# A change to a kernel

A Trainium2 kernel in raw Bass. Each change is traced through the code before it is run; then its result is given, and at the end why.

## The inputs

From the reference program:

~~~python
kernel_name = 'mk_conv_attn_hybrid_d2_conv_nchw256_r4_4fe627'
~~~

The reference program's inputs, by name, type and shape:

~~~text
x: float32 [4, 64, 16, 16]
L0_conv_wq: float32 [8, 64]
L0_conv_bq: float32 [8]
L0_conv_wk: float32 [8, 64]
L0_conv_bk: float32 [8]
L0_conv_wv: float32 [8, 64]
L0_conv_bv: float32 [8]
L0_conv_wo: float32 [64, 8]
L0_conv_bo: float32 [64]
L1_attn_Wcq: float32 [64, 24]
L1_attn_q_norm_w: float32 [24]
L1_attn_Wq_nope: float32 [24, 512]
L1_attn_Wq_rope: float32 [24, 256]
L1_attn_Wckv: float32 [64, 32]
L1_attn_kv_norm_w: float32 [32]
L1_attn_Wk_nope: float32 [32, 512]
L1_attn_Wv: float32 [32, 512]
L1_attn_Wk_rope: float32 [64, 16]
L1_attn_W_imp: float32 [64, 1]
L1_attn_Wsel_k: float32 [64, 768]
L1_attn_Wsel_v: float32 [64, 512]
L1_attn_Wwin_k: float32 [64, 768]
L1_attn_Wwin_v: float32 [64, 512]
L1_attn_Wgate: float32 [64, 3]
L1_attn_Wproj: float32 [512, 64]
L1_ffn_U_i: float32 [64, 64]
L1_ffn_V_i: float32 [64, 64]
L1_ffn_b_i: float32 [64]
L1_ffn_U_f: float32 [64, 64]
L1_ffn_V_f: float32 [64, 64]
L1_ffn_b_f: float32 [64]
L1_ffn_U_c: float32 [64, 64]
L1_ffn_V_c: float32 [64, 64]
L1_ffn_b_c: float32 [64]
L1_ffn_U_o: float32 [64, 64]
L1_ffn_V_o: float32 [64, 64]
L1_ffn_b_o: float32 [64]
~~~

## The kernel

This version passes the check below. Parts that the changes do not touch are left out, as marked.

~~~python
from contextlib import ExitStack
import concourse.bass as bass
from concourse import mybir
F32 = mybir.dt.float32
BF16 = mybir.dt.bfloat16
ALU = mybir.AluOpType
ACT = mybir.ActivationFunctionType
AX = mybir.AxisListType
NB, CH, T = 4, 64, 256
INNER = 8
NH, NOPE, ROPE, VD = 16, 32, 16, 32
HD = NOPE + ROPE
RQ, RKV = 24, 32
WINDOW, KEEP = 32, 128
NP = NH // 2
TB = T // 128
MAXROW, ROPEROW = 32, 48
NGRP = NH // 4
CQ, CKV, IMP, GATE = 0, RQ, RQ + RKV, RQ + RKV + 1
NCAT = GATE + 3
QROW, ONEROW, KROW = CH, CH + RQ, CH + 32
SCALE = float(HD) ** -0.5
FIRST = ("pair", "ident", "wqk", "bqk", "wv2", "wo9", "bv9")
STEPS = 8
QN = 64
NC = T // QN
NW = NC * NB
NG = NW * NP
START = 85
STREAM, ALONE_STREAM, BURST = 1800, 1536, 0
def conv_attn_lstm(nc, d, out):
    with ExitStack() as ctx:
        def sb(name, shape, dt=F32):
            return ctx.enter_context(nc.sbuf_tensor(name, shape, dt))
        def sem(name):
            return ctx.enter_context(nc.semaphore(name))
        K1 = [sb(f"K1{i}", [128, NB, NP, 128]) for i in range(TB)]
        KW = [sb(f"KW{i}", [128, NB, NP, 128]) for i in range(TB)]
        KS = sb("KS", [128, NB, NP, KEEP])
        QB = [sb(f"QB{i}", [128, NB, NP, 2 * QN]) for i in range(2)]
        V1 = [sb(f"V1{i}", [128, NB, NH * VD]) for i in range(TB)]
        VW = [sb(f"VW{i}", [128, NB, NH * VD]) for i in range(TB)]
        VS = sb("VS", [128, NB, NH * VD])
        def room(t):
            dims = "b g n" if len(t.shape) == 4 else "b n"
            flat, used = t[...].rearrange(f"p {dims} -> p ({dims})"), [0]
            def take(*shape):
                n = 1
                for s in shape:
                    n *= s
                at = used[0]
                used[0] += n
                assert used[0] <= flat.shape[1]
                v = flat[:, at:at + n]
                if len(shape) == 2:
                    return v.rearrange("p (a n) -> p a n", n=shape[1])
                if len(shape) == 3:
                    return v.rearrange("p (a k n) -> p a k n", k=shape[1], n=shape[2])
                return v
            return take
        in_k1, in_kw, in_v1, in_vw, in_ks = (room(t) for t in (K1[1], KW[1], V1[1], VW[1], KS))
        cp, cpt = in_k1(NB * TB, T), in_k1(NB * TB, TB, 128)
        xc, yc = in_kw(2, T), in_kw(2, T)
        qc, kc = in_kw(2, T)[0:CH], in_kw(2, T)[0:CH]
# ... lines 65 to 77 left out
        WX, WY, WK = (sb(n, [128, NP, 128]) for n in ("WX", "WY", "WK"))
        WV = sb("WV", [128, NH * VD])
        wsv = WK[0:CH, 0:4, :].rearrange("p g n -> p (g n)")
        krw = WK[0:CH, 4, :]
        CST, KT = sb("CST", [128, 2, T]), sb("KT", [128, T])
        CQT, SQT = CST[:, 0, :], CST[:, 1, :]
        ident16 = sb("ident16", [128, 128], BF16)
        masks16 = sb("masks16", [128, QN + 128], BF16)
        first16 = sb("first16", [128, 2 * QN], BF16)
        idle16 = in_ks(256).bitcast(BF16)
        u_half = sb("u_half", [CH + 1, 3, CH])
        v_half = sb("v_half", [128, 3, CH])
# ... lines 90 to 116 left out
        rab = sb("rab", [128, 2, 2, NB * QN])
        krp = sb("krp", [128, NB, QN])
        nm, den, rec = (sb(n, [128, 4, 3]) for n in ("nm", "den", "rec"))
        E = sb("E", [128, 4, 512])
        xsT = E[0:CH, 0, :].rearrange("p (b n) -> p b n", b=NB)
        ET = sb("ET", [128, 3, 512])
        OT = sb("OT", [128, NGRP * QN])
        xn2T = sb("xn2T", [CH + 1, T, NB])
        x2T = WY[0:CH].rearrange("p g n -> p (g n)").rearrange("p (b n) -> p b n", b=NB)
        hh = sb("hh", [128, 2 * STEPS, NB])
        hs = sb("hs", [CH, 2, STEPS, NB])
        half = sb("half", [CH, STEPS, NB])
        scan = sb("scan", [CH, 56])
        bank = [ctx.enter_context(nc.psum_tensor(f"bank{i}", [128, 512], F32)) for i in range(8)]
# ... lines 131 to 133 left out
        S = {n: sem(n) for n in names}
        block = ctx.enter_context(nc.Block())
        D = {"loads": 21 + 18}
        A_ = {"exp": 0, "cpt1": 9, "cpt3": 10, "gate": 11}
        E_BANK, P_BANK = (6, 7, 0, 1), (2, 3, 4, 5)
        S_BANK, T_BANK, O_BANK, LB, PJ = (0, 1, 5), 2, 3, 4, (6, 7)
        Y_AT = 256
        LOW, HIGH = slice(0, 64), slice(64, 128)
        NEW, CELL, O_AT = slice(64, 76), slice(66, 76, 3), 96
        def segments(ch):
            n = QN * (ch + 1)
            w = QN if ch == 0 else 128
            return [slice(0, n), slice(n, n + w), slice(n + w, n + w + KEEP)]
        def halves(ch):
            s = segments(ch)
            return [((0, 1), slice(0, s[1].stop)), ((2,), s[2])] if ch == 0 else \
                [((1, 2), slice(s[1].start, s[2].stop)), ((0,), s[0])]
        def summed(ch):
            s = segments(ch)
            return ((2,), s[2]) if ch in (1, 2) else halves(ch)[0]
        def blocks(ch):
            s = segments(ch)
            b = [(slice(128 * i, min(128 * i + 128, s[0].stop)), V1[i], min(128, s[0].stop - 128 * i))
                 for i in range(ch // 2 + 1)]
            b.append((s[1], VW[ch // 3], s[1].stop - s[1].start))
            b.append((s[2], VS, KEEP))
            return b
        uses = []
        def use(kind, i, ch, ring):
            at = ring[sum(u[3] in ring for u in uses) % len(ring)]
            uses.append((kind, i, ch, at))
        VALUES = ("V1", "VW", "VX", "VS", "X2T")
# ... lines 166 to 170 left out
        BEFORE = len(uses)
# ... lines 172 to 178 left out
        last = [[("Q", 0), ("VX", 0)], [("Q", 1), ("VX", 1)], [("Q", 2), ("VX", 2)], [("Q", 3), ("VX", 3)],
                [("Q", 4), ("kr", 0)], [("Q", 5), ("KW", 0)], [("K1", 0), ("KW", 1)], [("Q", 6), ("KW", 2)],
                [("K1", 1), ("KW", 3)], [("Q", 7), ("K1", 2)], [("K1", 3)]]
        M_AT, X_AT, SUM_AT, R_AT, T_AT, EV_AT, PV_AT = 1, 2, 3, 4, 7, 8, 10
        def due(h, later):
            g = (h - later) // 2
            return [g] if (h - later) % 2 == 0 and 0 <= g < NG else []
        def o_at(w):
            return 2 * (NP * w + NP - 1) + PV_AT + 1
        def tail_at(ch):
            return o_at(NB * ch + NB - 1) + 2
        X2T_AT, XNT_AT = 1, 7
        TAILS = {tail_at(ch) + later: (kind, ch, ch) for ch in range(NC)
                 for kind, later in (("X2T", X2T_AT), ("XNT", XNT_AT))}
        issued, taken, at_slot = {}, {}, {}
        for ch, pairs, lo, hi in ((1, plain, 2, 55), (2, mixed, 58, 123), (3, last, 130, 184)):
# ... lines 195 to 208 left out
        def taken_by(values, n):
            return sum((u[0] in VALUES) == values for u in uses[:n])
        def until(kind, ch):
            return max(n for n, u in enumerate(uses) if u[0] == kind and u[2] == ch) + 1
        def taken_in(h):
            return taken.get(h, [])
        def at(g):
            w = g // NP
            return w // NB, w % NB, g % NP
        def streamed(h):
            n = 0
            for i in range(2):
                for g in due(h, i):
                    cols = halves(at(g)[0])[i][1]
                    n += 4 * (cols.stop - cols.start)
            for g in due(h, T_AT):
                n += 256 * len(blocks(at(g)[0]))
            for g in due(h, PV_AT):
                n += g % 2 * 256 * len(blocks(at(g)[0]))
            n += 512 * len(issued.get(h, ()))
            return n
        def idle_columns(h):
            if h < START - 2:
                return 0
            if h < tail_at(NC - 1) + 8:
                want = STREAM - streamed(h)
            else:
                want = ALONE_STREAM
            if h % 16 == 14:
                want = max(want, 0) + BURST
            return 64 * max(want // 64, 0)
        def rows(ch):
            return slice(QN * (ch % 2), QN * (ch % 2) + QN)
        def tokens(ch):
            return slice(QN * ch, QN * ch + QN)
        PE = {n: i + 1 for i, n in enumerate(
# ... lines 245 to 247 left out
        def _(sp):
            xv = d["x"].rearrange("(j h) c n -> h c j n", h=2)
            for h in range(2):
                sp.dma_start(xc[64 * h:64 * h + 64, :, :], xv[h]).then_inc(S["x_ready"], 16)
            for k in FIRST:
                sp.dma_start(c[k][...], d[k][...]).then_inc(S["w_first"], 16)
            for r in (0, 64):
                for t, parts in ((CQT, ("cos", "cos", "cos")), (SQT, ("sin", "sin", "sin")), (KT, ("cos", "sin", "cos"))):
                    for k, to, n, frm in zip(parts, (0, MAXROW, ROPEROW), (32, ROPE, ROPE), (0, ROPEROW, ROPEROW)):
                        sp.dma_start(t[r + to:r + to + n, :], d[k][r + frm:r + frm + n, :]).then_inc(S["w_ready"], 16)
            for ch in range(NC):
                sp.wait_ge(S["y_done"], (ch + 1) * QN // STEPS)
                sp.dma_start(out.rearrange("b c n -> c b n")[:, :, tokens(ch)],
                             x2T[:, :, tokens(ch)]).then_inc(S["out_done"], 16)
            sp.wait_ge(S["out_done"], 16 * NC)
        @block.gpsimd
        def _(pool):
            made = [0]
            def const(ins):
                made[0] += 1
                ins.then_inc(S["pool_c"], 1)
                pool.wait_ge(S["pool_c"], made[0])
            const(nc.gpsimd.memset(idle16[:, :], 0.0))
            const(nc.gpsimd.memset(tok[:, :, ONEROW:KROW], 1.0))
# ... lines 272 to 278 left out
            const(nc.gpsimd.memset(scan[:, :], 0.0))
            nc.gpsimd.memset(hs[:, 0, :, :], 0.0).then_inc(S["hs_ready"], 1)
            nc.gpsimd.memset(hs[:, 1, :, :], 0.0).then_inc(S["hs_ready"], 1)
            const(nc.gpsimd.memset(scan[:, 1:13:3], 1.0))
            const(nc.gpsimd.memset(scan[:, 17:29:3], 1.0))
            D["const"] = made[0]
            const(nc.gpsimd.memset(QB[0][:, :, :, :], 0.0))
            const(nc.gpsimd.memset(QB[1][:, :, :, :], 0.0))
            pool.wait_ge(S["w_ready"], 16 * D["loads"])
            for r, t, frm in ((0, WX, wwb), (0, WY, wsb), (QROW, WX, WX), (QROW, WY, WY)):
                r1 = CH if r == 0 else KROW
# ... lines 290 to 300 left out
            def queries(n):
                _, p, ch, _ = uses[n]
                u = turned[0]
                turned[0] += 1
                pool.wait_ge(S["pjd"], taken_by(False, n) + 1)
                if ch >= 2 and p == 0:
                    pool.wait_ge(S["s_ready"], 2 * NB * NP * (ch - 1))
                for i in range(2):
                    r = slice(64 * i, 64 * i + 64)
                    if i == 1:
                        pool.wait_ge(S["pq"], 2 * u + 1)
                    nc.gpsimd.tensor_tensor(
                        QB[ch % 2][r, :, p, QN * i:QN * i + QN], rab[r, u % 2, 0, :].rearrange("p (b n) -> p b n", b=NB),
                        rab[r, u % 2, 1, :].rearrange("p (b n) -> p b n", b=NB), ALU.add).then_inc(S["pq"], 1)
                pool.wait_ge(S["pq"], 2 * u + 2)
            def normalise(g):
                pool.wait_ge(S["rc"], g + 1)
                ch = at(g)[0]
                for i, cols in enumerate(segments(ch)[0:2 if ch == 0 else 3]):
                    ins = nc.gpsimd.tensor_scalar(E[:, g % 4, cols], E[:, g % 4, cols], rec[:, g % 4, i:i + 1], None,
                                                  ALU.mult)
                ins.then_inc(S["nz"], 1)
            def chunk_outputs(k):
                pool.wait_ge(S["h_ready"], (k + 1) * STEPS + 1)
                nc.gpsimd.tensor_tensor(hs[:, k % 2, :, :], hh[0:CH, k % 2 * STEPS:(k % 2 + 1) * STEPS, :],
                                        half[:, :, :], ALU.mult).then_inc(S["hs_ready"], 1)
                pool.wait_ge(S["hs_ready"], k + 3)
                pool.wait_ge(S["pja"], taken_by(True, until("X2T", k * STEPS // QN)))
                cols = slice(k * STEPS, k * STEPS + STEPS)
                nc.gpsimd.tensor_tensor(x2T[:, :, cols], x2T[:, :, cols],
                                        hs[:, k % 2, :, :].rearrange("p t b -> p b t"),
                                        ALU.add).then_inc(S["y_done"], 1)
            for n in range(BEFORE):
                if uses[n][0] == "Q":
# ... lines 335 to 345 left out
        def _(dve):
            count = [0]
            def inc(ins):
                ins.then_inc(S["dve"], 1)
                count[0] += 1
                return count[0]
            def after(value):
                dve.wait_ge(S["dve"], value)
            def link(ins):
                after(inc(ins))
            v = nc.vector
            def rsqrt_start(y, x, n, r=slice(0, 128)):
                i = rint[r, 0:n]
                link(v.tensor_scalar(i, x.bitcast(mybir.dt.int32), 1, None, ALU.logical_shift_right))
                link(v.tensor_scalar(y.bitcast(mybir.dt.int32), i, -1.0, float(0x5F3759DF), ALU.mult, ALU.add))
            def rsqrt_turn(y, x, n, r=slice(0, 128)):
                t = rtmp[r, 0:n]
                link(v.scalar_tensor_tensor(out=t, in0=y, scalar=-0.5, in1=y, op0=ALU.mult, op1=ALU.mult))
                link(v.tensor_tensor(t, t, x, ALU.mult))
                link(v.scalar_tensor_tensor(out=y, in0=t, scalar=1.5, in1=y, op0=ALU.add, op1=ALU.mult))
            def rsqrt(y, x, n):
                rsqrt_start(y, x, n)
                for _ in range(3):
                    rsqrt_turn(y, x, n)
# ... lines 370 to 482 left out
            def row(a):
                return bank[a // 4][:, 256 * ((a // 2) % 2):256 * ((a // 2) % 2) + 256]
# ... lines 485 to 506 left out
            dve.wait_ge(S["pe"], PE["selT"])
            dve.wait_ge(S["pool_c"], D["const"])
            v.tensor_copy(xsT[:, :, :], bank[3][0:CH, :].rearrange("p (b n) -> p b n", b=NB)
                          ).then_inc(S["xs_ready"], 1)
            def halved(o, p):
                return o.rearrange("p (i b n) -> p i b n", i=p, b=NB)
            def project(n):
                kind, i, ch, at_bank = uses[n]
                o = bank[at_bank]
                dve.wait_ge(S["pj_ready"], n + 1)
                if kind == "KS":
                    v.tensor_tensor(KS[:, :, i, :], o[:, :].rearrange("p (b n) -> p b n", b=NB),
                                    KT[:, 0:KEEP].unsqueeze(1).broadcast_to([128, NB, KEEP]),
                                    ALU.mult).then_inc(S["pjd"], 1)
                    return
                if kind == "XNT":
                    v.tensor_copy(xn2T[0:CH, tokens(ch), :].rearrange("p t b -> p b t"),
                                  o[0:CH, 0:256].rearrange("p (b n) -> p b n", b=NB)).then_inc(S["pjd"], 1)
                    return
                here = slice(QN * (ch % 2), QN * (ch % 2) + QN)
                if kind == "kr":
                    v.tensor_tensor(krp[:, :, :], o[:, 0:NB * QN].rearrange("p (b n) -> p b n", b=NB),
                                    KT[:, tokens(ch)].unsqueeze(1).broadcast_to([128, NB, QN]),
                                    ALU.mult).then_inc(S["pjd"], 1)
                elif kind == "KW":
                    v.tensor_tensor(KW[ch // 2][:, :, 2 * i:2 * i + 2, here].rearrange("p b j n -> p j b n"),
                                    halved(o[:, :], 2),
                                    KT[:, tokens(ch)].unsqueeze(1).unsqueeze(1).broadcast_to([128, 2, NB, QN]),
                                    ALU.mult).then_inc(S["pjd"], 1)
                elif kind == "K1":
                    if i == 0:
                        dve.wait_ge(S["pjd"], taken_by(False, n))
                    v.tensor_tensor(K1[ch // 2][:, :, 2 * i:2 * i + 2, here].rearrange("p b j n -> p j b n"),
                                    halved(o[:, :], 2),
                                    krp[:, :, :].unsqueeze(1).broadcast_to([128, 2, NB, QN]),
                                    ALU.add).then_inc(S["pjd"], 1)
                else:
                    u = sum(w[0] == "Q" for w in uses[:n])
                    if u >= 2:
                        dve.wait_ge(S["pq"], 2 * u - 2)
                    v.tensor_tensor(rab[:, u % 2, :, :].rearrange("p i (b n) -> p i b n", b=NB), halved(o[:, :], 2),
                                    CST[:, :, tokens(ch)].unsqueeze(2).broadcast_to([128, 2, NB, QN]),
                                    ALU.mult).then_inc(S["pjd"], 1)
            def maxima(g, part):
                idx, cols = halves(at(g)[0])[part]
                dve.wait_ge(S["s_ready"], 2 * g + part + 1)
                v.tensor_reduce(nm[:, g % 4, idx[0]:idx[-1] + 1],
                                bank[S_BANK[(2 * g + part) % 3]][:, cols].rearrange("p (s n) -> p s n", s=len(idx)),
                                AX.X, ALU.max, negate=True).then_inc(S["mx"], 1)
            def sums(g):
                idx, cols = summed(at(g)[0])
                dve.wait_ge(S["ex"], 2 * g + 1)
                v.tensor_reduce(den[:, g % 4, idx[0]:idx[-1] + 1],
                                E[:, g % 4, cols].rearrange("p (s n) -> p s n", s=len(idx)), AX.X, ALU.add
                                ).then_inc(S["dn"], 1)
            def reciprocals(g):
                dve.wait_ge(S["dn"], g + 1)
                dve.wait_ge(S["ex"], 2 * g + 2)
                v.reciprocal(rec[:, g % 4, :], den[:, g % 4, :]).then_inc(S["rc"], 1)
                ch = at(g)[0]
                if ch == 0:
                    dve.wait_ge(S["rc"], g + 1)
                    cols = segments(ch)[2]
                    v.tensor_scalar(E[:, g % 4, cols], E[:, g % 4, cols], rec[:, g % 4, 2:3], None,
                                    ALU.mult).then_inc(S["nv"], 1)
            def outputs(w):
                dve.wait_ge(S["pv"], NGRP * (w + 1))
                v.tensor_copy(OT[:, :], bank[O_BANK][:, 0:Y_AT]).then_inc(S["od"], 1)
            def residual(w):
                ch, b = w // NB, w % NB
                r, a = rows(ch), TB * b + ch // 2
                dve.wait_ge(S["yr"], w + 1)
                v.tensor_tensor(x1[r, a, :], x1[r, a, :], bank[O_BANK][r, Y_AT:Y_AT + CH], ALU.add).then_inc(S["x2_done"], 1)
                dve.wait_ge(S["x2_done"], w + 1)
                link(v.bn_stats(bn[r, b, :], x1[r, a, :]))
                link(v.bn_aggr(mv[r, b, :], bn[r, b, :]))
            def tail(ch, step):
                r = rows(ch)
                if step == 0:
                    link(v.tensor_scalar(vare[r, 0:NB], mv[r, 0:NB, 1], 1e-5, None, ALU.add))
                    rsqrt_start(rstd[r, 0:NB], vare[r, 0:NB], NB, r)
                elif step <= 3:
                    rsqrt_turn(rstd[r, 0:NB], vare[r, 0:NB], NB, r)
                elif step <= 5:
                    for b in (0, 1) if step == 4 else (2, 3):
                        v.tensor_scalar(xm[r, b, :], x1[r, TB * b + ch // 2, :], mv[r, b, 0:1], rstd[r, b:b + 1],
                                        ALU.subtract, ALU.mult).then_inc(S["ln_done"], 1)
            def step_start(t):
                prev = (t - 1) % (2 * STEPS)
                dve.wait_ge(S["h_ready"], t + 1)
                v.scalar_tensor_tensor(out=scan[:, 18:30:3], in0=hh[0:CH, prev, :], scalar=0.5,
                                       in1=bank[LB][HIGH, CELL], op0=ALU.mult,
                                       op1=ALU.mult).then_inc(S["hc_ready"], 1)
            def step_cell(t):
                dve.wait_ge(S["hc_ready"], t + 1)
                dve.wait_ge(S["t_gate"], t + 1)
                dve.wait_ge(S["o_in"], t + 1)
                v.tensor_tensor_scan(bank[LB][HIGH, NEW], scan[:, 0:12], scan[:, 16:28], 0.0, ALU.mult,
                                     ALU.add).then_inc(S["c_new"], 1)
            def step_end(t):
                dve.wait_ge(S["t_cell"], t + 1)
                if t % STEPS == 0:
                    dve.wait_ge(S["hs_ready"], t // STEPS + 1)
                v.scalar_tensor_tensor(out=hh[0:CH, t % (2 * STEPS), :], in0=scan[:, 42:54:3], scalar=1.0,
                                       in1=scan[:, 30:42:3], op0=ALU.add,
                                       op1=ALU.mult).then_inc(S["h_ready"], 1)
# ... lines 613 to 618 left out
            for h in range(START + T):
# ... lines 620 to 636 left out
                        residual(w)
                if t >= 0:
                    step_cell(t)
                for ch in range(NC):
                    if 1 <= h - tail_at(ch) <= 6:
                        tail(ch, h - tail_at(ch) - 1)
                if t >= 0:
                    step_end(t)
        @block.scalar
        def _(act):
            a_ = nc.scalar
# ... lines 648 to 654 left out
            for e in range(4):
                act.wait_ge(S["dve"], D[f"cmax{e}"])
                for i in range(2):
                    a = 2 * e + i
                    a_.activation(cp[:, a, :], bank[E_BANK[e]][:, 256 * i:256 * i + 256], ACT.Exp,
                                  bias=cmax[:, a:a + 1], accum_out=csum[:, a:a + 1]).then_inc(S["act"], 1)
            for e in range(2):
                act.wait_ge(S["pe"], PE[f"ptr{2 * e + 1}"])
# ... lines 663 to 680 left out
            def exponentials(g, part):
                ch = at(g)[0]
                act.wait_ge(S["mx"], 2 * g + part + 1)
                if part == 0 and g >= 4:
                    act.wait_ge(S["tr"], g - 3)
                for i in halves(ch)[part][0]:
                    cols = segments(ch)[i]
                    kept = {} if i in summed(ch)[0] else {"accum_out": den[:, g % 4, i:i + 1]}
                    ins = a_.activation(E[:, g % 4, cols], bank[S_BANK[(2 * g + part) % 3]][:, cols], ACT.Exp,
                                        bias=nm[:, g % 4, i:i + 1], **kept)
                ins.then_inc(S["ex"], 1)
            def turned(g, part):
                cols = slice(256 * part, min(256 * part + 256, 128 * len(blocks(at(g)[0]))))
                if part == 0:
                    act.wait_ge(S["tr"], g + 1)
                    if g >= 3:
                        act.wait_ge(S["pv"], (g - 3) // 2 + 1)
                a_.activation(ET[:, g % 3, cols], bank[T_BANK][:, cols], ACT.Copy).then_inc(S["eva"], 1)
            def step_gates(t):
                act.wait_ge(S["g_in"], t + 1)
                o = 4 * (t % STEPS)
                a_.activation(scan[:, 2:30].rearrange("p (g x) -> p g x", g=2)[:, :, 0:12:3],
                              bank[LB][LOW, 0:8 * STEPS].rearrange("p (g n) -> p g n", g=2)[:, :, o:o + 4],
                              ACT.Tanh).then_inc(S["t_gate"], 1)
            def step_cell(t):
                act.wait_ge(S["c_new"], t + 1)
                apart = O_AT + 12 * (t % STEPS) - CELL.start
                a_.activation(scan[:, 30:54].rearrange("p (g x) -> p g x", g=2)[:, :, 0:12:3],
                              bank[LB][HIGH, CELL.start:CELL.start + 2 * apart].rearrange(
                                  "p (g x) -> p g x", g=2)[:, :, 0:12:3],
                              ACT.Tanh, scale=0.5).then_inc(S["t_cell"], 1)
# ... lines 712 to 730 left out
        def _(pe):
            mm, tr = nc.tensor.matmul, nc.tensor.transpose
            def part(out, lhsT, rhs, start):
                return mm(out, lhsT, rhs, start=start, stop=True, skip_group_check=True)
            def done(name, ins):
                ins.then_inc(S["pe"], 1)
                order.append(name)
                assert len(order) == PE[name], name
            def keep_awake(n, o):
                for _ in range(n):
                    mm(o[:, :], idle16[:, 0:128], idle16[:, :], start=True, stop=True)
# ... lines 742 to 787 left out
            def token_transposes(src, rows, banks, names, sem_done):
                for e in range(2):
                    for i in range(4):
                        n = tr(bank[banks[e]][0:rows, 128 * i:128 * i + 128], src[:, 4 * e + i, :], ident[:, :])
                    if sem_done is None:
                        done(names[e], n)
                    else:
                        n.then_inc(sem_done, 1)
# ... lines 796 to 826 left out
            def project(n, which):
                kind, i, ch, at_bank = uses[n]
                o = bank[at_bank]
                same = [m for m in range(n) if uses[m][3] == at_bank]
                if same and which != 1:
                    values = uses[same[-1]][0] in VALUES
                    pe.wait_ge(S["pja" if values else "pjd"], taken_by(values, same[-1] + 1))
                low, high = slice(0, CH), slice(CH, 128)
                here = slice(128 * (ch // 2), 128 * (ch // 2) + 128)
                last = None
                if kind in ("X2T", "XNT"):
                    r = rows(ch)
                    if kind == "XNT":
                        pe.wait_ge(S["ln_done"], NB * (ch + 1))
                    else:
                        pe.wait_ge(S["x2_done"], NB * (ch + 1))
                    for b in range(NB):
                        src = xm[r, b, :] if kind == "XNT" else x1[r, TB * b + ch // 2, :]
                        last = tr(o[0:CH, QN * b:QN * b + QN], src, ident[r, r])
                elif kind == "kr":
                    if which != 1:
                        part(o[:, 0:128], krw, tokT[low, 0:2, tokens(ch)], True)
                    if which != 0:
                        last = part(o[:, 128:256], krw, tokT[low, 2:4, tokens(ch)], False)
                elif kind in ("V1", "VW", "VX", "VS"):
                    if kind == "V1":
                        src, w = tokT[high, i, here], WV[high, :]
                    elif kind == "VS":
                        src, w = xsT[:, i, :], wsv
                    else:
                        src, w = tokT[low, i, here if kind == "VW" else slice(QN, QN + 128)], WV[low, :]
                    if which != 1:
                        part(o[:, 0:256], src, w[:, 0:256], True)
                    if which != 0:
                        last = part(o[:, 256:512], src, w[:, 256:512], False)
                elif kind == "KS":
                    last = part(o[:, :], WY[low, i, :], xsT[:, :, :], True)
                else:
                    for j in range(2):
                        if which == 1 - j:
                            continue
                        if kind == "Q":
                            w, src = (WX, WY)[j][high, i, :], tokT[high, :, tokens(ch)]
                        elif kind == "KW":
                            w, src = WX[low, 2 * i + j, :], tokT[low, :, tokens(ch)]
                        else:
                            w, src = WK[high, 2 * i + j, :], tokT[high, :, tokens(ch)]
                        last = part(o[:, 256 * j:256 * j + 256], w, src, j == 0)
                if which != 0:
                    last.then_inc(S["pj_ready"], 1)
            def scores(g, half):
                ch, b, p = at(g)
                o, (s1, sw, ss) = bank[S_BANK[(2 * g + half) % 3]], segments(ch)
                q = QB[ch % 2][:, b, p, :]
                if half == 0 and p == 0 and b == 0:
                    pe.wait_ge(S["pjd"], taken_by(False, until("K1", ch) if ch else BEFORE))
                    pe.wait_ge(S["pq"], 2 * NP * (ch + 1))
                if 2 * g + half == 2:
                    pe.wait_ge(S["pja"], taken_by(True, BEFORE))
                if 2 * g + half >= 3:
                    pe.wait_ge(S["ex"], 2 * g + half - 2)
                idle(o, idle_columns(2 * g + half))
                if ch == 0:
                    if half == 0:
                        part(o[:, 0:2 * QN], ident16[:, :], first16[:, :], True)
                        part(o[:, s1], q, K1[0][:, b, p, 0:QN], False)
                        last = part(o[:, sw], q, KW[0][:, b, p, 0:QN], False)
                    else:
                        last = part(o[:, ss], q, KS[:, b, p, :], True)
                elif half == 0:
                    part(o[:, sw], ident16[:, :], masks16[:, QN:], True)
                    if ch == 2:
                        part(o[:, sw.start:sw.start + QN], q, KW[0][:, b, p, QN:], False)
                        part(o[:, sw.start + QN:sw.stop], q, KW[1][:, b, p, 0:QN], False)
                    else:
                        part(o[:, sw], q, KW[ch // 2][:, b, p, 0:sw.stop - sw.start], False)
                    last = part(o[:, ss], q, KS[:, b, p, :], False)
                else:
                    first = min(s1.stop, 128)
                    part(o[:, s1.stop - QN:s1.stop], ident16[:, :], masks16[:, 0:QN], True)
                    last = part(o[:, 0:first], q, K1[0][:, b, p, 0:first], False)
                    if s1.stop > 128:
                        last = part(o[:, 128:s1.stop], q, K1[1][:, b, p, 0:s1.stop - 128], False)
                last.then_inc(S["s_ready"], 1)
            def idle(o, n):
                for at_ in range(0, n, 512):
                    m = min(512, n - at_)
                    mm(o[:, 0:m], ident16[:, :], ident16[:, 0:64].unsqueeze(1).broadcast_to([128, m // 64, 64]),
                       start=True, stop=True)
            def transposes(g):
                ch = at(g)[0]
                pe.wait_ge(S["nz"], g + 1)
                if ch == 0:
                    pe.wait_ge(S["nv"], g + 1)
                if g >= 1:
                    pe.wait_ge(S["eva"], 2 * g)
                for i, (cols, _, n) in enumerate(blocks(ch)):
                    last = tr(bank[T_BANK][0:n, 128 * i:128 * i + 128], E[:, g % 4, cols], ident[:, :])
                last.then_inc(S["tr"], 1)
            def outputs(q):
                g = 2 * q
                ch, b, p = at(g)
                w = g // NP
                pe.wait_ge(S["eva"], 2 * g + 4)
                if ch == 2 and p == 0:
                    pe.wait_ge(S["pja"], taken_by(True, [u[:2] for u in uses].index(("VX", b)) + 1))
                if g == 0:
                    pe.wait_ge(S["pja"], taken_by(True, BEFORE))
                if p == 0:
                    pe.wait_ge(S["x2_done"], w)
                cols = slice(QN * (p // 2), QN * (p // 2) + QN)
                for i, (_, val, n) in enumerate(blocks(ch)):
                    for j in range(4):
                        at_ = 128 * i + QN * (j % 2)
                        head = 2 * p + j
                        last = part(bank[O_BANK][32 * j:32 * j + 32, cols], val[0:n, b, VD * head:VD * head + VD],
                                    ET[0:n, (g + j // 2) % 3, at_:at_ + QN], i == 0 and p == 0)
                last.then_inc(S["pv"], 1)
            def project_out(w):
                pe.wait_ge(S["od"], w + 1)
                for i in range(NGRP):
                    last = part(bank[O_BANK][rows(w // NB), Y_AT:Y_AT + CH], OT[:, QN * i:QN * i + QN],
                                c["wproj"][:, i, :], i == 0)
                last.then_inc(S["yr"], 1)
            def step(t):
                pe.wait_ge(S["h_ready"], t + 1)
                prev = hh[:, (t - 1) % (2 * STEPS), :]
                for g in range(2):
                    o = 4 * (STEPS * g + t % STEPS)
                    last = part(bank[LB][LOW, o:o + 4], v_half[:, g, :], prev, False)
                last.then_inc(S["g_in"], 1)
                pe.wait_ge(S["hc_ready"], t + 1)
                if t % STEPS == 0:
                    part(bank[LB][HIGH, O_AT:O_AT + 12 * STEPS:3], u_half[:, 2, :], xn2T[:, t:t + STEPS, :], True)
                o = O_AT + 12 * (t % STEPS)
                part(bank[LB][HIGH, o:o + 12:3], v_half[:, 2, :], prev, False).then_inc(S["o_in"], 1)
            def next_inputs(t):
                if t >= 1:
                    pe.wait_ge(S["t_gate"], t)
                if t % QN == 0:
                    pe.wait_ge(S["pjd"], taken_by(False, until("XNT", t // QN)))
                for g in range(2):
                    part(bank[LB][LOW, 32 * g:32 * g + 32], u_half[:, g, :], xn2T[:, t:t + STEPS, :], g == 0)
# ... lines 970 to 974 left out
            for h in range(START + T):
                t = h - START
                if t >= 0:
                    step(t)
                for g in due(h, PV_AT):
                    if g % 2 == 1:
                        outputs(g // 2)
                if h % 2 == 0:
                    for n, which in issued.get(h, ()):
                        project(n, which)
                for i in range(2):
                    for g in due(h, i):
                        scores(g, i)
                if h % 2 == 1:
                    for n, which in issued.get(h, ()):
                        project(n, which)
                for g in due(h, T_AT):
                    transposes(g)
                for w in range(NW):
                    if o_at(w) + 1 == h:
                        project_out(w)
                if h >= 2 * NG and t < T - 1:
                    if h == 2 * NG:
                        pe.wait_ge(S["ex"], 2 * NG - 2)
                    idle(bank[S_BANK[(2 * NG) % 3]], idle_columns(h))
                if t >= -1 and (t + 1) % STEPS == 0 and t + 1 < T:
# ... lines 1001 to 1020 left out
    def heads(rows, nope, rope, one):
        w = np.zeros((2, rows, NP, 2, 64), f)
        if nope is not None:
            w[0, :len(nope), :, :, 0:NOPE] = nope.reshape(-1, NP, 2, NOPE)
        if rope is not None:
            r = rope.reshape(-1, NP, 2, 2, ROPE // 2)
            w[0, :len(rope), :, :, ROPEROW:] = r.reshape(-1, NP, 2, ROPE)
            w[1, :len(rope), :, :, ROPEROW:] = r[:, :, :, ::-1].reshape(-1, NP, 2, ROPE)
        if one is not None:
            w[0, ONEROW, :, :, MAXROW + one] = 1.0
        return w.reshape(2, rows, NP, 128)
# ... lines 1032 to 1052 left out
    half = ROPE // 2
# ... lines 1054 to 1059 left out
    causal, window = np.where(d >= 0, f(0), low), np.where((d >= 0) & (d < WINDOW), f(0), low)
# ... lines 1061 to 1067 left out
def kernel(**inputs):
    import concourse.bacc as _bacc
    from concourse.bass_utils import run_bass_kernel_spmd as _run
    arrays = _host(inputs)
    nc = _bacc.Bacc("TRN2", target_bir_lowering=False, num_devices=1)
    d = {k: nc.dram_tensor(k + "_dram", v.shape, mybir.dt.from_np(v.dtype), kind="ExternalInput").ap()
         for k, v in arrays.items()}
    out = nc.dram_tensor("out_dram", (NB, CH, T), F32, kind="ExternalOutput").ap()
    conv_attn_lstm(nc, d, out)
    r = _run(nc, [{k + "_dram": v for k, v in arrays.items()}], core_ids=[0])
    return r.results[0]["out_dram"].reshape(NB, CH, 16, 16)
~~~

## The check

Each version is built for the chip and then run in the instruction-level simulator with its race detector on. The run must end, and the outputs must be finite and agree with the reference within bounds. A version can fail by a data race, a semaphore race, a deadlock, NaN or inf, wrong values, a read of memory that it has not written, or a refusal by the build. The simulator fills memory that was never written with NaN and refuses most reads of bytes that still belong to an earlier tile. The race detector takes semaphore waits and drains, with what follows from them, as order. Queue order serves between TensorE's matmuls and transposes, except in the row-tile case below; on another engine it does not order a compute instruction's write after an earlier compute instruction's read, whatever the distance. It also counts as data races, when nothing orders them, two engines on one PSUM bank and 32-partition quadrant, reads included; two matmuls from different row tiles of one tiling mode into one bank and quadrant; and two Pool instructions in which different Q7 cores both read or both write the same 16 partitions, the cores being counted from each operand's start partition. A wait on an engine's compute instruction covers its earlier compute instructions. Most reads of SBUF or PSUM bytes last written under another tensor's name are refused, padding included.

## Change 1, to the kernel above

~~~diff
--- before.py
+++ after.py
@@ -27,17 +27,17 @@
 NW = NC * NB
 NG = NW * NP
 START = 85
-STREAM, ALONE_STREAM, BURST = 1800, 1536, 0
+FIRST_STREAM, STREAM, ALONE_STREAM = 1000, 1600, 1536
 def conv_attn_lstm(nc, d, out):
     with ExitStack() as ctx:
         def sb(name, shape, dt=F32):
             return ctx.enter_context(nc.sbuf_tensor(name, shape, dt))
         def sem(name):
             return ctx.enter_context(nc.semaphore(name))
-        K1 = [sb(f"K1{i}", [128, NB, NP, 128]) for i in range(TB)]
-        KW = [sb(f"KW{i}", [128, NB, NP, 128]) for i in range(TB)]
+        K1 = sb("K1", [128, NB, NP, T])
+        KW = sb("KW", [128, NB, NP, T])
         KS = sb("KS", [128, NB, NP, KEEP])
-        QB = [sb(f"QB{i}", [128, NB, NP, 2 * QN]) for i in range(2)]
+        QB = [sb(f"QB{i}", [128, NB, NP, QN]) for i in range(2)]
         V1 = [sb(f"V1{i}", [128, NB, NH * VD]) for i in range(TB)]
         VW = [sb(f"VW{i}", [128, NB, NH * VD]) for i in range(TB)]
         VS = sb("VS", [128, NB, NH * VD])
@@ -58,7 +58,7 @@
                     return v.rearrange("p (a k n) -> p a k n", k=shape[1], n=shape[2])
                 return v
             return take
-        in_k1, in_kw, in_v1, in_vw, in_ks = (room(t) for t in (K1[1], KW[1], V1[1], VW[1], KS))
+        in_k1, in_kw, in_v1, in_vw, in_ks = (room(t) for t in (K1, KW, V1[1], VW[1], KS))
         cp, cpt = in_k1(NB * TB, T), in_k1(NB * TB, TB, 128)
         xc, yc = in_kw(2, T), in_kw(2, T)
         qc, kc = in_kw(2, T)[0:CH], in_kw(2, T)[0:CH]
@@ -144,13 +144,13 @@
             n = QN * (ch + 1)
             w = QN if ch == 0 else 128
             return [slice(0, n), slice(n, n + w), slice(n + w, n + w + KEEP)]
-        def halves(ch):
+        def parts(ch):
             s = segments(ch)
             return [((0, 1), slice(0, s[1].stop)), ((2,), s[2])] if ch == 0 else \
-                [((1, 2), slice(s[1].start, s[2].stop)), ((0,), s[0])]
+                [((0,), s[0]), ((1, 2), slice(s[1].start, s[2].stop))]
         def summed(ch):
             s = segments(ch)
-            return ((2,), s[2]) if ch in (1, 2) else halves(ch)[0]
+            return (1, (2,), s[2]) if ch in (1, 2) else (0 if ch == 0 else 1,) + parts(ch)[0 if ch == 0 else 1]
         def blocks(ch):
             s = segments(ch)
             b = [(slice(128 * i, min(128 * i + 128, s[0].stop)), V1[i], min(128, s[0].stop - 128 * i))
@@ -179,7 +179,7 @@
         last = [[("Q", 0), ("VX", 0)], [("Q", 1), ("VX", 1)], [("Q", 2), ("VX", 2)], [("Q", 3), ("VX", 3)],
                 [("Q", 4), ("kr", 0)], [("Q", 5), ("KW", 0)], [("K1", 0), ("KW", 1)], [("Q", 6), ("KW", 2)],
                 [("K1", 1), ("KW", 3)], [("Q", 7), ("K1", 2)], [("K1", 3)]]
-        M_AT, X_AT, SUM_AT, R_AT, T_AT, EV_AT, PV_AT = 1, 2, 3, 4, 7, 8, 10
+        M_AT, X_AT, SUM_AT, R_AT, T_AT, EV_AT, PV_AT = 1, 1, 3, 4, 7, 8, 10
         def due(h, later):
             g = (h - later) // 2
             return [g] if (h - later) % 2 == 0 and 0 <= g < NG else []
@@ -217,10 +217,8 @@
             return w // NB, w % NB, g % NP
         def streamed(h):
             n = 0
-            for i in range(2):
-                for g in due(h, i):
-                    cols = halves(at(g)[0])[i][1]
-                    n += 4 * (cols.stop - cols.start)
+            for g in due(h, 0):
+                n += 2 * (segments(at(g)[0])[2].stop)
             for g in due(h, T_AT):
                 n += 256 * len(blocks(at(g)[0]))
             for g in due(h, PV_AT):
@@ -229,13 +227,13 @@
             return n
         def idle_columns(h):
             if h < START - 2:
-                return 0
-            if h < tail_at(NC - 1) + 8:
+                want = 0 if h < 8 else 2 * FIRST_STREAM - streamed(h) - streamed(h - 1) if h % 2 == 1 else 0
+            elif h < 2 * NG:
+                want = 2 * STREAM - streamed(h) - streamed(h - 1) if h % 2 == 1 else 0
+            elif h < tail_at(NC - 1) + 8:
                 want = STREAM - streamed(h)
             else:
                 want = ALONE_STREAM
-            if h % 16 == 14:
-                want = max(want, 0) + BURST
             return 64 * max(want // 64, 0)
         def rows(ch):
             return slice(QN * (ch % 2), QN * (ch % 2) + QN)
@@ -282,8 +280,6 @@
             const(nc.gpsimd.memset(scan[:, 1:13:3], 1.0))
             const(nc.gpsimd.memset(scan[:, 17:29:3], 1.0))
             D["const"] = made[0]
-            const(nc.gpsimd.memset(QB[0][:, :, :, :], 0.0))
-            const(nc.gpsimd.memset(QB[1][:, :, :, :], 0.0))
             pool.wait_ge(S["w_ready"], 16 * D["loads"])
             for r, t, frm in ((0, WX, wwb), (0, WY, wsb), (QROW, WX, WX), (QROW, WY, WY)):
                 r1 = CH if r == 0 else KROW
@@ -305,14 +301,10 @@
                 pool.wait_ge(S["pjd"], taken_by(False, n) + 1)
                 if ch >= 2 and p == 0:
                     pool.wait_ge(S["s_ready"], 2 * NB * NP * (ch - 1))
-                for i in range(2):
-                    r = slice(64 * i, 64 * i + 64)
-                    if i == 1:
-                        pool.wait_ge(S["pq"], 2 * u + 1)
-                    nc.gpsimd.tensor_tensor(
-                        QB[ch % 2][r, :, p, QN * i:QN * i + QN], rab[r, u % 2, 0, :].rearrange("p (b n) -> p b n", b=NB),
-                        rab[r, u % 2, 1, :].rearrange("p (b n) -> p b n", b=NB), ALU.add).then_inc(S["pq"], 1)
-                pool.wait_ge(S["pq"], 2 * u + 2)
+                nc.gpsimd.tensor_tensor(
+                    QB[ch % 2][:, :, p, :], rab[:, u % 2, 0, :].rearrange("p (b n) -> p b n", b=NB),
+                    rab[:, u % 2, 1, :].rearrange("p (b n) -> p b n", b=NB), ALU.add).then_inc(S["pq"], 1)
+                pool.wait_ge(S["pq"], u + 1)
             def normalise(g):
                 pool.wait_ge(S["rc"], g + 1)
                 ch = at(g)[0]
@@ -523,39 +515,38 @@
                     v.tensor_copy(xn2T[0:CH, tokens(ch), :].rearrange("p t b -> p b t"),
                                   o[0:CH, 0:256].rearrange("p (b n) -> p b n", b=NB)).then_inc(S["pjd"], 1)
                     return
-                here = slice(QN * (ch % 2), QN * (ch % 2) + QN)
                 if kind == "kr":
                     v.tensor_tensor(krp[:, :, :], o[:, 0:NB * QN].rearrange("p (b n) -> p b n", b=NB),
                                     KT[:, tokens(ch)].unsqueeze(1).broadcast_to([128, NB, QN]),
                                     ALU.mult).then_inc(S["pjd"], 1)
                 elif kind == "KW":
-                    v.tensor_tensor(KW[ch // 2][:, :, 2 * i:2 * i + 2, here].rearrange("p b j n -> p j b n"),
+                    v.tensor_tensor(KW[:, :, 2 * i:2 * i + 2, tokens(ch)].rearrange("p b j n -> p j b n"),
                                     halved(o[:, :], 2),
                                     KT[:, tokens(ch)].unsqueeze(1).unsqueeze(1).broadcast_to([128, 2, NB, QN]),
                                     ALU.mult).then_inc(S["pjd"], 1)
                 elif kind == "K1":
                     if i == 0:
                         dve.wait_ge(S["pjd"], taken_by(False, n))
-                    v.tensor_tensor(K1[ch // 2][:, :, 2 * i:2 * i + 2, here].rearrange("p b j n -> p j b n"),
+                    v.tensor_tensor(K1[:, :, 2 * i:2 * i + 2, tokens(ch)].rearrange("p b j n -> p j b n"),
                                     halved(o[:, :], 2),
                                     krp[:, :, :].unsqueeze(1).broadcast_to([128, 2, NB, QN]),
                                     ALU.add).then_inc(S["pjd"], 1)
                 else:
                     u = sum(w[0] == "Q" for w in uses[:n])
                     if u >= 2:
-                        dve.wait_ge(S["pq"], 2 * u - 2)
+                        dve.wait_ge(S["pq"], u - 1)
                     v.tensor_tensor(rab[:, u % 2, :, :].rearrange("p i (b n) -> p i b n", b=NB), halved(o[:, :], 2),
                                     CST[:, :, tokens(ch)].unsqueeze(2).broadcast_to([128, 2, NB, QN]),
                                     ALU.mult).then_inc(S["pjd"], 1)
             def maxima(g, part):
-                idx, cols = halves(at(g)[0])[part]
+                idx, cols = parts(at(g)[0])[part]
                 dve.wait_ge(S["s_ready"], 2 * g + part + 1)
                 v.tensor_reduce(nm[:, g % 4, idx[0]:idx[-1] + 1],
                                 bank[S_BANK[(2 * g + part) % 3]][:, cols].rearrange("p (s n) -> p s n", s=len(idx)),
                                 AX.X, ALU.max, negate=True).then_inc(S["mx"], 1)
             def sums(g):
-                idx, cols = summed(at(g)[0])
-                dve.wait_ge(S["ex"], 2 * g + 1)
+                part, idx, cols = summed(at(g)[0])
+                dve.wait_ge(S["ex"], 2 * g + part + 1)
                 v.tensor_reduce(den[:, g % 4, idx[0]:idx[-1] + 1],
                                 E[:, g % 4, cols].rearrange("p (s n) -> p s n", s=len(idx)), AX.X, ALU.add
                                 ).then_inc(S["dn"], 1)
@@ -637,11 +628,11 @@
                         residual(w)
                 if t >= 0:
                     step_cell(t)
+                if t >= 0:
+                    step_end(t)
                 for ch in range(NC):
                     if 1 <= h - tail_at(ch) <= 6:
                         tail(ch, h - tail_at(ch) - 1)
-                if t >= 0:
-                    step_end(t)
         @block.scalar
         def _(act):
             a_ = nc.scalar
@@ -683,9 +674,9 @@
                 act.wait_ge(S["mx"], 2 * g + part + 1)
                 if part == 0 and g >= 4:
                     act.wait_ge(S["tr"], g - 3)
-                for i in halves(ch)[part][0]:
+                for i in parts(ch)[part][0]:
                     cols = segments(ch)[i]
-                    kept = {} if i in summed(ch)[0] else {"accum_out": den[:, g % 4, i:i + 1]}
+                    kept = {} if i in summed(ch)[1] else {"accum_out": den[:, g % 4, i:i + 1]}
                     ins = a_.activation(E[:, g % 4, cols], bank[S_BANK[(2 * g + part) % 3]][:, cols], ACT.Exp,
                                         bias=nm[:, g % 4, i:i + 1], **kept)
                 ins.then_inc(S["ex"], 1)
@@ -874,40 +865,35 @@
                         last = part(o[:, 256 * j:256 * j + 256], w, src, j == 0)
                 if which != 0:
                     last.then_inc(S["pj_ready"], 1)
-            def scores(g, half):
+            def scores(g):
                 ch, b, p = at(g)
-                o, (s1, sw, ss) = bank[S_BANK[(2 * g + half) % 3]], segments(ch)
-                q = QB[ch % 2][:, b, p, :]
-                if half == 0 and p == 0 and b == 0:
+                s1, sw, ss = segments(ch)
+                if p == 0 and b == 0:
                     pe.wait_ge(S["pjd"], taken_by(False, until("K1", ch) if ch else BEFORE))
-                    pe.wait_ge(S["pq"], 2 * NP * (ch + 1))
-                if 2 * g + half == 2:
+                    pe.wait_ge(S["pq"], NP * (ch + 1))
+                if g == 1:
                     pe.wait_ge(S["pja"], taken_by(True, BEFORE))
-                if 2 * g + half >= 3:
-                    pe.wait_ge(S["ex"], 2 * g + half - 2)
-                idle(o, idle_columns(2 * g + half))
+                k1 = (s1, K1[:, b, p, tokens(0).start:tokens(ch).stop])
+                window = slice(max(tokens(ch).stop - 128, 0), tokens(ch).stop)
+                kw, ks = (sw, KW[:, b, p, window]), (ss, KS[:, b, p, :])
                 if ch == 0:
-                    if half == 0:
-                        part(o[:, 0:2 * QN], ident16[:, :], first16[:, :], True)
-                        part(o[:, s1], q, K1[0][:, b, p, 0:QN], False)
-                        last = part(o[:, sw], q, KW[0][:, b, p, 0:QN], False)
-                    else:
-                        last = part(o[:, ss], q, KS[:, b, p, :], True)
-                elif half == 0:
-                    part(o[:, sw], ident16[:, :], masks16[:, QN:], True)
-                    if ch == 2:
-                        part(o[:, sw.start:sw.start + QN], q, KW[0][:, b, p, QN:], False)
-                        part(o[:, sw.start + QN:sw.stop], q, KW[1][:, b, p, 0:QN], False)
-                    else:
-                        part(o[:, sw], q, KW[ch // 2][:, b, p, 0:sw.stop - sw.start], False)
-                    last = part(o[:, ss], q, KS[:, b, p, :], False)
+                    plan = [(slice(0, sw.stop), first16[:, :], [k1, kw]), (None, None, [ks])]
                 else:
-                    first = min(s1.stop, 128)
-                    part(o[:, s1.stop - QN:s1.stop], ident16[:, :], masks16[:, 0:QN], True)
-                    last = part(o[:, 0:first], q, K1[0][:, b, p, 0:first], False)
-                    if s1.stop > 128:
-                        last = part(o[:, 128:s1.stop], q, K1[1][:, b, p, 0:s1.stop - 128], False)
-                last.then_inc(S["s_ready"], 1)
+                    plan = [(tokens(ch), masks16[:, 0:QN], [k1]), (sw, masks16[:, QN:], [kw, ks])]
+                for part_, (cols, mask, keys) in enumerate(plan):
+                    u = 2 * g + part_
+                    o = bank[S_BANK[u % 3]]
+                    if u >= 3:
+                        pe.wait_ge(S["ex"], u - 2)
+                    where = [(r, slice(64, 128) if (r.start == 0) == (part_ == 1) else slice(0, 64))
+                             for r in (slice(0, 64), slice(64, 128))]
+                    if mask is not None:
+                        for r, to in where:
+                            part(o[to, cols], ident16[r, r], mask[r], True)
+                    for n, (cols, k) in enumerate(keys):
+                        for r, to in where:
+                            last = part(o[to, cols], QB[ch % 2][r, b, p, :], k[r], mask is None and n == 0)
+                    last.then_inc(S["s_ready"], 1)
             def idle(o, n):
                 for at_ in range(0, n, 512):
                     m = min(512, n - at_)
@@ -935,9 +921,10 @@
                 if p == 0:
                     pe.wait_ge(S["x2_done"], w)
                 cols = slice(QN * (p // 2), QN * (p // 2) + QN)
-                for i, (_, val, n) in enumerate(blocks(ch)):
+                for i, (cols_in, val, n) in enumerate(blocks(ch)):
+                    crossed = cols_in.start >= parts(ch)[1][1].start
                     for j in range(4):
-                        at_ = 128 * i + QN * (j % 2)
+                        at_ = 128 * i + QN * ((j + crossed) % 2)
                         head = 2 * p + j
                         last = part(bank[O_BANK][32 * j:32 * j + 32, cols], val[0:n, b, VD * head:VD * head + VD],
                                     ET[0:n, (g + j // 2) % 3, at_:at_ + QN], i == 0 and p == 0)
@@ -950,16 +937,16 @@
                 last.then_inc(S["yr"], 1)
             def step(t):
                 pe.wait_ge(S["h_ready"], t + 1)
-                prev = hh[:, (t - 1) % (2 * STEPS), :]
+                prev = hh[0:CH, (t - 1) % (2 * STEPS), :]
                 for g in range(2):
                     o = 4 * (STEPS * g + t % STEPS)
-                    last = part(bank[LB][LOW, o:o + 4], v_half[:, g, :], prev, False)
+                    last = part(bank[LB][LOW, o:o + 4], v_half[0:CH, g, :], prev, False)
                 last.then_inc(S["g_in"], 1)
                 pe.wait_ge(S["hc_ready"], t + 1)
                 if t % STEPS == 0:
                     part(bank[LB][HIGH, O_AT:O_AT + 12 * STEPS:3], u_half[:, 2, :], xn2T[:, t:t + STEPS, :], True)
                 o = O_AT + 12 * (t % STEPS)
-                part(bank[LB][HIGH, o:o + 12:3], v_half[:, 2, :], prev, False).then_inc(S["o_in"], 1)
+                part(bank[LB][HIGH, o:o + 12:3], v_half[0:CH, 2, :], prev, False).then_inc(S["o_in"], 1)
             def next_inputs(t):
                 if t >= 1:
                     pe.wait_ge(S["t_gate"], t)
@@ -976,18 +963,17 @@
                 t = h - START
                 if t >= 0:
                     step(t)
+                for g in due(h, 0):
+                    scores(g)
                 for g in due(h, PV_AT):
                     if g % 2 == 1:
                         outputs(g // 2)
-                if h % 2 == 0:
-                    for n, which in issued.get(h, ()):
-                        project(n, which)
-                for i in range(2):
-                    for g in due(h, i):
-                        scores(g, i)
-                if h % 2 == 1:
-                    for n, which in issued.get(h, ()):
-                        project(n, which)
+                for n, which in issued.get(h, ()):
+                    project(n, which)
+                if h < 2 * NG and idle_columns(h) > 0:
+                    g = h // 2 + 1
+                    pe.wait_ge(S["ex"], 2 * g - 2)
+                    idle(bank[S_BANK[2 * g % 3]], idle_columns(h))
                 for g in due(h, T_AT):
                     transposes(g)
                 for w in range(NW):
~~~

### Trace

1. The diff in order.
- Constants: `FIRST_STREAM`, `STREAM`, `ALONE_STREAM`; `BURST` goes.
- `K1` and `KW` become single [128, 4, 8, 256] tensors; `QB` halves to 64 columns; scratch rooms move to the whole `K1` and `KW`.
- `halves` becomes `parts` with the order swapped for ch >= 1; `summed` also returns a part. `X_AT` goes from 2 to 1.
- `streamed` and `idle_columns` are rewritten; below `2 * NG` idle runs at odd h.
- Pool: the QB memsets go; one add per query and one `pq` increment instead of two.
- DVE: new K1/KW slices, `pq` wait u-1, `sums` wait by part, `step_end` before `tail`.
- PE: `scores(g)` does both parts with 64-row operands; `outputs` reads crossed columns; `step` uses 64 rows; loop order changes.

2. Tiles in `scores`. Part 0: r = 0:64 gives `(True) == (False)`, so to = 0:64; r = 64:128 goes to 64:128. Part 1 crosses them: 0:64 to 64:128 and 64:128 to 0:64. Do two row tiles meet in one bank and quadrant? Within a unit each quadrant has one row tile, for mask and keys alike. Unit u+3 reuses the bank with the other part, hence the other row tile. `pe.wait_ge(S["ex"], u - 2)` demands the exponentials of unit u-3, which followed its `s_ready`. The reuse is ordered by a semaphore, so no row-tile collision.

3. Accumulation bits. For ch >= 1 part 0, the mask on `tokens(ch)` uses start True and clears the bank's bits in the two quadrants written, per the Trainium skill's PSUM page. K1 then adds on the masked columns and overwrites the rest. Part 1: mask on sw (128 wide), kw adds, ks overwrites. Chunk 0 part 1 has no mask, and `mask is None and n == 0` gives start True. Widest end is 256+128+128 = 512, one bank. The start for one row range does not clear the other's quadrants. Sound.

4. Meaning of the crossing. Each partition keeps its own `nm`, `den` and `rec` per segment, and a segment lies wholly in one part, so maxima, sums and scaling stay consistent. After the transpose, a crossed block has head 1 in columns 0:64 and head 0 in 64:128. `crossed` is `cols_in.start >= parts(ch)[1][1].start`: chunk 0 threshold 128, only VS; chunk 1 threshold 128, VW (128) and VS (256); chunk 3 threshold 256, likewise. `QN * ((j + crossed) % 2)` picks the right half. Masks: a crossed row takes `mask[r]` of its own head; both heads need the same token mask. The lines of `_host` filling it are partly left out, but the row pairing follows r on both sides, so values hold.

5. Query add. The old padded QB put head i in rows 64i and columns 64i. The new one puts both heads' rows in columns 0:64, and each matmul contracts only its own 64 rows: the same product. No byte is left unwritten, since `QB[ch % 2][:, :, p, :]` covers all partitions, b and n for each p, and PE waits `NP * (ch + 1)`: 8, 16, 24, 32. DVE use u overwrites rab[u%2] after use u-2, needing pq = u-1, as written. QB reuse at ch 2 waits s_ready 64, all of chunk 0's units. Counts agree.

6. Key slices. Window for ch 0: 0:64; ch 1: 0:128; ch 2: 64:192; ch 3: 128:256. These match the former split pieces. Later chunks' writes touch other tokens than those being read, interleaved in the same tensor; the bytes are disjoint.

7. Scratch aliasing. cp and cpt take 2048+2048 floats, formerly all of K1[1], which was written only for chunks 2 and 3. Now they cover b = 0, 1 of K1 and are hit by chunk 0's K1 writes. Could PE still be reading cpt, or could anything else be in use? DVE waits `PE["selT"]` before its xsT copy, and the `project` definition follows that copy. If cpt's PE reads come before selT, that wait covers them; matmuls complete in program order, and ACT's cp writes precede the PE reads. For KW, xc, yc, qc and kc are early convolution data. Other takers may stand in lines 65 to 77, which are left out. If `wwb` were there, the KW projection itself needs the WX that Pool makes from it. No visible late reader is found; a small uncertainty stays.

8. Parts and counts. `summed`: ch 0 is (0, (0,1), 0:128); ch 1 and 2 (1, (2,), s[2]); ch 3 (1, (1,2), ...). The wait is `2 * g + part + 1`. Indices outside it are accumulated by ACT, and each den column has exactly one writer. `reciprocals` waits dn g+1 and ex 2g+2, so all three are present.

9. Deadlock with `X_AT` = 1. The loop callers are left out; taking parts to be due at base+part, scores(g) is at h = 2g, maxima at 2g+1 and 2g+2, exponentials at the same h, sums at 2g+3. Scores(g) waits at most for ex 2g-1, an ACT item at h = 2g-1. That waits for mx at DVE h = 2g-1, which needs s_ready from PE at 2g-2. E reuse needs transposes(g-4) at 2g-1, and exponentials(g, 0) are at 2g+1. Sums wait for ACT at 2g+2. Each of these backward edges reaches an earlier slot. DVE `step_cell` waits for `t_gate` in the same slot, but the left-out body stands before it, so maxima may precede it. No cycle appears.

10. Idle at odd h = 2k+1: g = k+1, waits ex 2k, i.e. unit 2k-1, the former owner of bank S_BANK[(2k+2)%3]. At h = 255 it is bank index 256%3 = 1, last unit 253, covered by 254. Its DVE maximum came before that exponential. Bank 5's first use is unit 2, g = 1, where `pja` is awaited; idle starts at h = 9, later. Idle is a 128-row matmul followed by 64-row ones in that bank: different tiling modes, in queue order. `outputs` already mixes n = 64 and 128 in one bank in chunk 0. Columns are multiples of 64, at most 512 each.

11. `step`: hh and v_half cut to rows 0:64. DVE writes only `hh[0:CH]`, so the lower rows carry no state, and the bias rides in row 64 of u_half. K = 65 is a 128-row tile and K = 64 a 64-row one at row 0: again mixed modes, no pair of row tiles of one mode. The left-out lines that fill v_half cannot be checked.

12. `step_end` before `tail`: tail finishes its fifth and last step at tail_at+6, XNT at +7; no shared buffer. Scores before outputs: `outputs` waits for eva of the previous slots. Operands start at partition 0 or 64, both legal tile positions. SBUF shrinks by 16 KiB in QB.

13. Forecast: every traced access is ordered and the crossing is undone consistently. The riskiest new access is the two row tiles sharing a score bank, closed by the disjoint `to` quadrants and `pe.wait_ge(S["ex"], u - 2)`. Remaining doubt lies in the scratch under K1/KW and the left-out callers. A pass is expected.

Verdict before the run: it passes the check (chance of passing: 77 in 100).

### Result

The version passed the check.

## Why change 1 passed

A near version failed with a data race:

~~~text
PsumBankConflict: PSUM bank conflict (core 0): Activation READ(bank5) and the earlier PE WRITE(bank5) both use PSUM bank 5, partitions 0-31, and nothing orders them: the earlier instruction is PE instruction #302 and engine Activation is only synchronized with PE instructions through #291.
Prior Instruction I-7620 :  PE Matmult out=[dt.float32@bank5_set:[[512, 128], [1, 448]]] in=[dt.bfloat16@ident16_set:[[128, 128], [0, 7], [1, 64]], dt.bfloat16@ident16_set:[[128, 128], [1, 128]]] start_tensor_calc=True stop_tensor_calc=True tile_size=(128, 128) tile_position=(0, 0) 
[cut]
~~~

From that version to this one:

~~~diff
--- before.py
+++ after.py
@@ -228,5 +228,5 @@
         def idle_columns(h):
             if h < START - 2:
-                want = 2 * FIRST_STREAM - streamed(h) - streamed(h - 1) if h % 2 == 1 else 0
+                want = 0 if h < 8 else 2 * FIRST_STREAM - streamed(h) - streamed(h - 1) if h % 2 == 1 else 0
             elif h < 2 * NG:
                 want = 2 * STREAM - streamed(h) - streamed(h - 1) if h % 2 == 1 else 0
@@ -973,6 +973,5 @@
                 if h < 2 * NG and idle_columns(h) > 0:
                     g = h // 2 + 1
-                    if g >= 2:
-                        pe.wait_ge(S["ex"], 2 * g - 2)
+                    pe.wait_ge(S["ex"], 2 * g - 2)
                     idle(bank[S_BANK[2 * g % 3]], idle_columns(h))
                 for g in due(h, T_AT):
~~~

The tightest place is the idle matmul, which PE now issues after `scores(g)` into a bank of the `S_BANK` ring. Writing that bank is safe only once its last readers on ScalarE and VectorE are done. At odd h the code takes `g = h // 2 + 1`, waits `pe.wait_ge(S["ex"], 2 * g - 2)` and writes `bank[S_BANK[2 * g % 3]]`. The bank's last score unit is 2g-3, whose exponential brings `ex` to 2g-2, and its maximum came before that exponential.

On the first trip that wait says nothing of readers from before the attention. For g = 1 it is `ex` >= 0, which is no wait, and the bank is `S_BANK[2]`, bank 5. ScalarE also reads bank 5 before the attention. `want = 0 if h < 8` keeps idle out until h = 9, where g = 5 and PE waits for `ex` >= 8.

The near version lacked that guard and skipped the wait for g < 2. Its message shows a PE matmul on `ident16` writing 448 columns of bank 5, unordered with a ScalarE read of bank 5. That is likely the first idle, at h = 1. The rule, two engines on one bank and quadrant unordered, comes from the check and the PSUM page.

On a chip. No chip run of this version is shown, and a pass in the simulator leaves that open.

The trace in hindsight. The forecast was right. Step 10 decided it: it takes the bank's former owner, the wait on `ex` and the start at h = 9. Its ground for bank 5, "g = 1, where `pja` is awaited", holds as well: the guard `h < 8` puts every idle after `scores(1)` at h = 2, where PE waits for `pja`, while an idle at h = 1 comes before that wait.

Step 12 is false in "tail finishes its fifth and last step at tail_at+6": the calls run for offsets 1 to 6 with steps 0 to 5, so step 5 is the sixth.

Step 7 rests on left-out lines for the scratch rooms, step 9 on the left-out loop callers, step 4 partly on `_host`. The pass settles, for the simulator, the doubts about scratch under `K1` and `KW`, the deadlock and the mask rows.

To carry over. When filler matmuls are moved into a ring of PSUM banks, check the first trips: a wait that counts the ring's own releases is empty there and does not cover an earlier phase's readers of the same bank.
